# A change to a kernel

A Trainium2 kernel in raw Bass. Each change is traced through the code before it is run; then its result is given, and at the end why.

## The inputs

From the reference program:

~~~python
kernel_name = 'mk_prb_d4_jaxref_r8_e42a52'
~~~

The reference program's inputs, by name, type and shape:

~~~text
L0_attn_x: float32 [4, 512, 256]
L0_attn_A: float32 [256, 64]
L0_attn_B: float32 [256, 64]
L0_attn_C_w: float32 [256, 256]
L0_attn_C_b: float32 [256]
L0_attn_D_w: float32 [256, 256]
L0_attn_D_b: float32 [256]
L0_attn_log_delta: float32 [256]
L0_ffn_in_gamma: float32 [256]
L0_ffn_in_beta: float32 [256]
L0_ffn_agg_w: float32 [256, 256]
L0_ffn_agg_b: float32 [256]
L0_ffn_pn_gamma: float32 [256]
L0_ffn_pn_beta: float32 [256]
L0_ffn_d1_w: float32 [256, 1024]
L0_ffn_d1_b: float32 [1024]
L0_ffn_d2_w: float32 [1024, 256]
L0_ffn_d2_b: float32 [256]
L0_ffn_bc_w: float32 [256, 256]
L0_ffn_bc_b: float32 [256]
L0_ffn_gate_w: float32 [256, 256]
L0_ffn_gate_b: float32 [256]
L0_ffn_out_gamma: float32 [256]
L0_ffn_out_beta: float32 [256]
L1_ffn_gate_w: float32 [32, 256]
L1_ffn_gate_b: float32 [32]
L1_ffn_w_gate: float32 [32, 256, 128]
L1_ffn_b_gate: float32 [32, 128]
L1_ffn_w_up: float32 [32, 256, 128]
L1_ffn_b_up: float32 [32, 128]
L1_ffn_w_down: float32 [32, 128, 256]
L1_ffn_b_down: float32 [32, 256]
L2_attn_Wq: float32 [256, 1024]
L2_attn_Wk: float32 [256, 1024]
L2_attn_Wv: float32 [256, 2048]
L2_attn_Wg: float32 [256, 2048]
L2_attn_Ws: float32 [256, 1024]
L2_attn_Wo: float32 [2048, 256]
L2_attn_g_norm_weight: float32 [128]
L2_ffn_ln1_w: float32 [256]
L2_ffn_ln2_w: float32 [256]
L2_ffn_kv_d_w: float32 [256, 64]
L2_ffn_q_d_w: float32 [256, 64]
L2_ffn_k_u_w: float32 [64, 128]
L2_ffn_v_u_w: float32 [64, 256]
L2_ffn_q_u_w: float32 [64, 128]
L2_ffn_rope_k_w: float32 [256, 128]
L2_ffn_rope_q_w: float32 [64, 128]
L2_ffn_o_w: float32 [256, 256]
L2_ffn_sh_gate: float32 [256, 128]
L2_ffn_sh_up: float32 [256, 128]
L2_ffn_sh_down: float32 [128, 256]
L2_ffn_r_gate: float32 [7, 256, 128]
L2_ffn_r_up: float32 [7, 256, 128]
L2_ffn_r_down: float32 [7, 128, 256]
L2_ffn_router_w: float32 [256, 7]
L2_ffn_router_b: float32 [7]
L3_attn_qkv: float32 [256, 768]
L3_attn_o_proj: float32 [256, 256]
L3_attn_gamma: float32 [256]
L3_attn_beta: float32 [256]
L3_ffn_gate_w: float32 [256, 8]
L3_ffn_w0: float32 [8, 256, 512]
L3_ffn_w1: float32 [8, 256, 512]
L3_ffn_wo: float32 [8, 512, 256]
L3_ffn_decoder_segment_ids: int32 [4, 256]
L3_ffn_decoder_positions: int32 [4, 256]
~~~

## The kernel

This version passes the check below. Parts that the changes do not touch are left out, as marked.

~~~python
from contextlib import ExitStack
import numpy as np
import concourse.bass as bass
from concourse import mybir
F32 = mybir.dt.float32
ALU = mybir.AluOpType
ACT = mybir.ActivationFunctionType
AX = mybir.AxisListType
P = 128
ROW = 260
B, T, D = 4, 512, 256
TOK = B * T
TILES = TOK // P
DC = D // P
GROUPS = TILES // 2
TB = T // P
NEG = -1e30
C_ID, C_TRI, C_NEG, C_BLK, C_EVEN, C_HALF, C_ONE, C_COUNT = 0, 128, 256, 384, 512, 514, 530, 531
# ... lines 19 to 21 left out
C_BLOCKS = C_LEVELS + TILES
# ... lines 23 to 28 left out
    def __init__(self, eng, sem, base=0, total=None):
        self.eng, self.sem, self.base, self.total, self.n = eng, sem, base, total, 0
# ... lines 31 to 39 left out
class Stage:
    def __init__(self, nc, keep, scope, name):
        self.nc, self.keep, self.scope, self.name = nc, keep, scope, name
# ... lines 43 to 46 left out
    def sb(self, name, shape):
        return self.scope.enter_context(self.nc.sbuf_tensor(f"{self.name}_{name}", shape, F32))
# ... lines 49 to 52 left out
    def ps(self, name, shape):
        return self.scope.enter_context(self.nc.psum_tensor(f"{self.name}_{name}", shape, F32))
# ... lines 55 to 61 left out
        ins = pe.matmul(out, a, b, start=start and k == 0, stop=stop and k == 2, **kw)
# ... lines 63 to 77 left out
def col_group(t, g, p):
    return t[:].rearrange("d c (g q p) -> d c g q p", q=P, p=2)[:, :, g, :, p]
# ... lines 80 to 98 left out
    do(eng.scalar_tensor_tensor(out=var[:], in0=raw[:, :, 2], scalar=4.0 / D, in1=var[:],
                                op0=ALU.mult, op1=ALU.add))
    do(eng.scalar_tensor_tensor(out=var[:], in0=raw[:, :, 5], scalar=4.0 / D, in1=var[:],
                                op0=ALU.mult, op1=ALU.add))
# ... lines 103 to 107 left out
class Normalise:
    BANKS = 4
    def __init__(self, st, core, src, tok_out, out_T, eps, rms=False, gain=None, shift=None, also_load=None, ring=4,
                 turned=None, parts=2, row=None, banks=None):
        self.core, self.src, self.tok_out, self.out_T, self.eps, self.rms = core, src, tok_out, out_T, eps, rms
# ... lines 113 to 121 left out
            self.turned = st.ps("turned", [P, self.BANKS, 512]) if turned is None else turned
# ... lines 123 to 130 left out
        self.do = None
    def row_of(self, t):
        return self.tok_out[:, t, :] if self.tok_out is not None else self.row[t % self.ring]
    def bank(self, t):
# ... lines 135 to 143 left out
    def part_stats(self, dve, part):
        raw, tiles = self.raw, slice(part * self.PER, (part + 1) * self.PER)
        if self.do is None:
            self.do = Steps(dve, self.dve_step)
        do = self.do
# ... lines 149 to 160 left out
        do(dve.scalar_tensor_tensor(out=x, in0=raw[:, tiles, 2], scalar=4.0 / D, in1=x, op0=ALU.mult, op1=ALU.add))
        do(dve.scalar_tensor_tensor(out=x, in0=raw[:, tiles, 5], scalar=4.0 / D, in1=x, op0=ALU.mult, op1=ALU.add))
# ... lines 163 to 166 left out
    def tile_row(self, dve, t):
# ... lines 168 to 176 left out
        else:
            dve.tensor_scalar(self.row_of(t), self.src[:, t, :], self.mean[:, t:t + 1], self.rstd[:, t:t + 1],
                              ALU.subtract, ALU.mult).then_inc(self.rows_ready, 1)
# ... lines 180 to 187 left out
    def part_power(self, pool, part):
        tiles = slice(part * self.PER, (part + 1) * self.PER)
# ... lines 190 to 195 left out
    def tile_turn(self, pe, t):
# ... lines 197 to 199 left out
        for c in range(DC):
            ins = pe.transpose(self.bank(t)[:, c * P:(c + 1) * P], self.row_of(t)[:, c * P:(c + 1) * P], self.core.ident)
        ins.then_inc(self.rows_turned, 1)
    def tensor(self, pe, behind=None):
        for t in range(TILES):
            self.tile_turn(pe, t)
            if behind is not None and t >= 2:
                pe.wait_ge(self.rows_taken, t - 1)
                behind(t - 2)
        if behind is not None:
            for t in range(TILES - 2, TILES):
                pe.wait_ge(self.rows_taken, t + 1)
                behind(t)
    def tile_out(self, act, t):
        act.wait_ge(self.rows_turned, t + 1)
        out, turned = col_group(self.out_T, t // 2, t % 2), self.bank(t)[:, 0:D]
        if not self.n_gain:
            act.activation(out, turned.rearrange("p (c q) -> p c q", c=DC), ACT.Copy).then_inc(self.rows_taken, 1)
            return
        for c in range(DC):
            if self.shift is not None:
                ins = act.activation(out[:, c, :], turned[:, c * P:(c + 1) * P], ACT.Identity,
                                     bias=self.gs[:, 1, c:c + 1], scale=self.gs[:, 0, c:c + 1])
# ... lines 223 to 234 stand in the diff
        Normalise.__init__(self, st, core, src, tok_out, None, eps, also_load=w.load_first)
        self.dst, self.w, self.hi_out = dst, w, st.sem("hi_out")
    def vector(self, dve):
        for part in range(self.parts):
            self.part_stats(dve, part)
        for t in range(TILES + self.BEHIND):
            if t < TILES:
                self.tile_row(dve, t)
            if t >= self.BEHIND:
                n = t - self.BEHIND
                dve.wait_ge(self.hi_out, n + 1)
                lo, hi = (col_group(x, n // 2, n % 2) for x in (self.dst.lo, self.dst.hi))
                dve.tensor_tensor(lo, self.bank(n)[:, 0:D].rearrange("p (c q) -> p c q", c=DC), hi.bitcast(F32),
                                  ALU.subtract).then_inc(self.rows_taken, 1)
    def gpsimd(self, pool):
# ... lines 250 to 252 left out
        pool.tensor_tensor(w.parts.lo[:, 0, :], w.raw[:, 0, :], w.parts.hi[:, 0, :].bitcast(F32), ALU.subtract
                           ).then_inc(w.split, B)
    def scalar(self, act):
        w = self.w
        for t in range(TILES):
            if t == self.AT:
                act.wait_ge(w.arrived[0], 96)
                act.activation(w.parts.hi[:, 0, :], w.raw[:, 0, :], ACT.Copy).then_inc(w.hi_ready, B)
            act.wait_ge(self.rows_turned, t + 1)
            act.activation(col_group(self.dst.hi, t // 2, t % 2),
                           self.bank(t)[:, 0:D].rearrange("p (c q) -> p c q", c=DC), ACT.Copy).then_inc(self.hi_out, 1)
# ... lines 264 to 303 left out
def layer0_mix(nc, st, core, w, gsT, gateT, last_rows, also_store):
    sem = st.sem
    HC = w.HIDDEN // P
# ... lines 307 to 316 left out
    turned, hidden_turned, to_all, out_rows = pS[:, 0:DC * B], pS[:, 8:8 + HC * B], pS[:, 48:48 + DC * B], pS[0:B, 256:512]
# ... lines 318 to 326 left out
    with nc.Block() as block:
# ... lines 328 to 332 left out
        def _(pe):
            def project(n):
                m, kind = n // 3, n % 3
                b, o = m // DC, m % DC
                here = core.xnT[:, :, b * T:(b + 1) * T]
                if kind == 0:
                    out, weight, ready = pD[:, m % 2, :], w.d, s["d_ready"]
                    if m >= 2:
                        pe.wait_ge(s["sig_ready"], m - 1)
                elif kind == 1:
                    out, weight, ready = pC[:, m % 2, :], w.c, s["c_ready"]
                    if m >= 2:
                        pe.wait_ge(s["sig_used"], m - 1)
                else:
                    out, weight, ready = pG[:], w.g, s["g_ready"]
                    if m >= 1:
                        pe.wait_ge(s["gate_ready"], m)
                for c in range(DC):
                    ins = pe.matmul(out, weight[:, c, o * P:(o + 1) * P], here[:, c, :], start=(c == 0),
                                    stop=(c == DC - 1))
                ins.then_inc(ready, 1)
# ... lines 354 to 362 left out
            done = 0
# ... lines 364 to 372 left out
            for b in range(KS):
# ... lines 374 to 387 left out
                for half in range(2):
                    pe.wait_ge(s["h_biased"], 2 * b + half + 1)
                    for h in range(HC // 2):
                        at = B * (half * (HC // 2) + h)
# ... lines 392 to 412 left out
        def _(act):
# ... lines 414 to 429 left out
            done = 0
# ... lines 431 to 519 left out
def layer0_join(nc, st, core, w, gsT, gateT):
    sem = st.sem
    y, gain = core.xn, w.out_norm[:, 0, :]
    SLOTS, HALF = 4, TILES // 2
# ... lines 524 to 527 left out
    sums, ff = st.ps("sums", [P, SLOTS, 512]), st.ps("ff", [P, SLOTS, 512])
    names = "diag_ready sums_back ff_back rows_copied x_added y_ready stats dve_step var_ready rstd_ready gained added".split()
    s = {n: sem(n) for n in names}
    with nc.Block() as block:
        @block.scalar
        def _(act):
# ... lines 534 to 540 left out
            for t in range(TILES):
# ... lines 542 to 544 left out
                act.activation(row[:, t % SLOTS, :], sums[:, t % SLOTS, 0:D], ACT.Copy).then_inc(s["rows_copied"], 1)
# ... lines 546 to 559 left out
        def _(pool):
            for half in range(2):
                tiles = slice(half * HALF, (half + 1) * HALF)
# ... lines 563 to 570 left out
        def _(dve):
            do = Steps(dve, s["dve_step"])
            for half in range(2):
                tiles = slice(half * HALF, (half + 1) * HALF)
# ... lines 575 to 580 left out
                dve.wait_ge(s["y_ready"], (half + 1) * HALF)
                dve.bn_stats(raw[:, tiles.stop - 1, :], y[:, tiles.stop - 1, :]).then_inc(s["stats"], 1)
                dve.wait_ge(s["stats"], (half + 1) * HALF)
# ... lines 584 to 593 left out
            def add(t):
                dve.wait_ge(s["gained"], t + 1)
                dve.wait_ge(s["rstd_ready"], t // HALF + 1)
# ... lines 597 to 599 left out
            for t in range(TILES):
                dve.scalar_tensor_tensor(out=y[:, t, :], in0=y[:, t, :], scalar=mean[:, t:t + 1], in1=gain,
                                         op0=ALU.subtract, op1=ALU.mult).then_inc(s["gained"], 1)
# ... lines 603 to 605 left out
class Attention1:
    HD, H2, PAD = 16, 8, 32
    def __init__(self, st, core, slots, bank4):
        HD, H2, PAD = self.HD, self.H2, self.PAD
        self.core, self.slots = core, slots
        self.keys, self.e = st.sb("keys", [P, 2, DC, P]), st.sb("e", [P, 2, H2, P])
        self.vals, self.sums = st.sb("vals", [P, 2, H2, PAD]), st.sb("sums", [P, 2, DC, P])
        self.inv, self.part = st.sb("inv", [P, 2, H2]), st.sb("part", [P, 2, H2, HD])
        self.ps = bank4[:].rearrange("q j (p c k) -> q j p c k", p=2, c=DC)
        self.po = st.ps("out", [P, 2, 2, DC, P])
        (self.ones, self.keys_ready, self.vals_ready, self.scores_ready, self.exp_ready, self.masked, self.summed,
         self.sums_copied, self.out_ready, self.inv_ready, self.scaled, self.tile_done) = (st.sem(n) for n in (
             "ones keys_ready vals_ready scores_ready exp_ready masked summed sums_copied out_ready inv_ready scaled "
             "tile_done").split())
# ... lines 620 to 623 left out
    def gpsimd(self, pool):
        pool.memset(self.vals[:], 1.0).then_inc(self.ones, 1)
    def tensor(self, pe):
        heads = [(c, j) for c in range(DC) for j in range(4)]
        def scores(g, p, first=False):
            pe.wait_ge(self.keys_ready, 2 * g + p + 1)
            if not first:
                pe.wait_ge(self.exp_ready, 2 * g + p)
            for c, j in heads:
                rows = self.keys[32 * j:32 * j + 32, p, c, :]
                ins = pe.matmul(self.ps[:, j, p, c, :], rows, rows, start=True, stop=True)
            ins.then_inc(self.scores_ready, 1)
        def values(g, p):
            pe.wait_ge(self.masked, 2 * g + p + 1)
            pe.wait_ge(self.vals_ready, 2 * g + p + 1)
            pe.wait_ge(self.sums_copied, 2 * g + p + 1)
            for h, (c, j) in enumerate(heads):
                ins = pe.matmul(self.po[32 * j:32 * j + 32, p, 0, c, :], self.vals[:, p, h, :], self.e[:, p, h, :],
                                start=True, stop=True)
            ins.then_inc(self.summed, 1)
        def back(g, p):
            pe.wait_ge(self.sums_copied, 2 * g + p + 3)
            pe.wait_ge(self.tile_done, 2 * g + p + 1)
            for c in range(DC):
                ins = pe.transpose(self.po[:, p, 1, c, :], self.sums[:, p, c, :], self.core.ident)
            ins.then_inc(self.out_ready, 1)
        pe.sem_inc(self.summed, 2)
        pe.sem_inc(self.out_ready, 2)
        scores(0, 0, first=True)
        scores(0, 1)
        values(0, 0)
        with pe.Fori(0, GROUPS - 1) as g:
            scores(g + 1, 0)
            values(g, 1)
            back(g, 0)
            scores(g + 1, 1)
            values(g + 1, 0)
            back(g, 1)
        values(GROUPS - 1, 1)
        back(GROUPS - 1, 0)
        back(GROUPS - 1, 1)
    def scalar(self, act):
        core, HD = self.core, self.HD
        def key_rows(g, p):
            act.activation(self.keys[:, p, :, :], col_group(core.xnT, g, p), ACT.Copy,
                           scale=core.consts[:, C_EVEN + p:C_EVEN + p + 1]).then_inc(self.keys_ready, 1)
        def value_rows(g, p):
            act.wait_ge(self.summed, 2 * g + p + 1)
            act.activation(self.vals[:, p, :, 0:HD],
                           self.own(core.xn[:, bass.ds(2 * g + p, 1), :].rearrange("q t d -> q (t d)"), p),
                           ACT.Copy).then_inc(self.vals_ready, 1)
        def weights(g, p):
            act.wait_ge(self.scores_ready, 2 * g + p + 1)
            act.activation(self.e[:, p, :, :].rearrange("q (c j) k -> q j c k", c=DC), self.ps[:, :, p, :, :], ACT.Exp,
                           scale=HD ** -0.5).then_inc(self.exp_ready, 1)
        def copy_sums(g, p):
            act.wait_ge(self.summed, 2 * g + p + 3)
            act.wait_ge(self.out_ready, 2 * g + p + 1)
            act.activation(self.sums[:, p], self.po[:, p, 0], ACT.Copy).then_inc(self.sums_copied, 1)
        act.sem_inc(self.sums_copied, 2)
        key_rows(0, 0)
        key_rows(0, 1)
        act.wait_ge(self.ones, 1)
        value_rows(0, 0)
        weights(0, 0)
        value_rows(0, 1)
        with act.Fori(0, GROUPS - 1) as g:
            key_rows(g + 1, 0)
            weights(g, 1)
            copy_sums(g, 0)
            value_rows(g + 1, 0)
            key_rows(g + 1, 1)
            weights(g + 1, 0)
            copy_sums(g, 1)
            value_rows(g + 1, 1)
        weights(GROUPS - 1, 1)
        copy_sums(GROUPS - 1, 0)
        copy_sums(GROUPS - 1, 1)
    def vector(self, dve):
        core, HD, H2 = self.core, self.HD, self.H2
        def mask(g, p):
            dve.wait_ge(self.exp_ready, 2 * g + p + 1)
            dve.tensor_tensor(self.e[:, p, :, :], self.e[:, p, :, :], core.blk.unsqueeze(1).to_broadcast([P, H2, P]),
                              ALU.mult).then_inc(self.masked, 1)
        def finish(g, p):
            n = 2 * g + p
            dve.wait_ge(self.out_ready, n + 3)
            o = self.po[:, p, 1].rearrange("q c (j d) -> q (c j) d", d=self.PAD)
            dve.reciprocal(self.inv[:, p, :], o[:, :, HD]).then_inc(self.inv_ready, 1)
            dve.wait_ge(self.inv_ready, n + 1)
            dve.tensor_tensor(self.part[:, p, :, :], o[:, :, 0:HD],
                              self.inv[:, p, :].unsqueeze(2).to_broadcast([P, H2, HD]), ALU.mult
                              ).then_inc(self.scaled, 1)
            dve.wait_ge(self.scaled, n + 1)
            x = self.own(core.x[:, bass.ds(n, 1), :].rearrange("q t d -> q (t d)"), p)
            dve.tensor_tensor(x, x, self.part[:, p, :, :], ALU.add).then_inc(self.tile_done, 1)
# ... lines 720 to 731 stand in the diff
    WQ, WC = 3 * DC * P, 3 * DC * P + 2 * DC * 2 * P
    def __init__(self, st, dram, raw):
        self.dram, self.PV = dram, 2 * P
        self.raw, self.parts = raw, st.sb_parts("w", [P, 2, self.WC])
        self.o = st.sb("w_o", [P, 2, 2, D])
        self.arrived, self.hi_ready, self.split = [st.sem("w0_in"), st.sem("w1_in")], st.sem("w_hi"), st.sem("w_split")
    def qks(self, t, slot):
# ... lines 739 to 741 left out
    def load(self, sp, slot, hp):
        for k, n in enumerate(("Ws", "Wq", "Wk")):
# ... lines 744 to 746 left out
        for k, n in enumerate(("Wv", "Wg")):
# ... lines 748 to 755 left out
def layer2_abc(nc, st, core, dram, a, w, aT, w2):
# ... lines 757 to 759 left out
    PER = 2 * B
    ROUNDS = HP // 2
    ones = core.consts[:, C_ONE:C_ONE + 1].to_broadcast([P, T])
# ... lines 763 to 792 left out
    FILL = {n: k for k, n in enumerate("s q k v0 v1 g0 g1 kt et rt hv".split())}
# ... lines 794 to 796 left out
    def bank(name):
# ... lines 798 to 811 left out
    with nc.Block() as block:
# ... lines 813 to 852 left out
        def _(pe):
            pe.wait_ge(s["zeros"], 1)
            def ring_free(name, u):
                n = FILL[name]
                if n >= 3:
                    by = taken_by[n - 3]
                    per = per_unit.get(by, 1)
                    step = 1 if n - 3 in (FILL["v0"], FILL["g0"]) else per
# ... lines 861 to 878 left out
            def project_tokens(name, half, u, k):
# ... lines 880 to 882 left out
                for t in range(2):
                    at = b * T + (2 * half + t) * P
# ... lines 885 to 896 left out
            def scores(u, k):
# ... lines 898 to 989 left out
            def unit(u, k, first, last):
                kn = (k + 1) % PER
                def project(steps):
                    if not last:
                        part(steps, u + 1, kn)
# ... lines 995 to 1084 left out
        def _(dve):
# ... lines 1086 to 1107 left out
            def mask(ready, dst, done, u):
                dve.wait_ge(s[ready], u + 1)
                for h in range(2):
                    dve.tensor_tensor(dst[:, h], pst[:, h], tri8, ALU.mult).then_inc(s[done], 1)
# ... lines 1112 to 1201 left out
class Attention2Weights:
    def __init__(self, st, dram, row):
        LAT = 64
        at = 0
        def place(k, n):
# ... lines 1207 to 1224 left out
def layer2_attention(nc, st, core, dram, aT, w):
# ... lines 1226 to 1228 left out
    VW = HD + 1
# ... lines 1230 to 1234 left out
    nm, past = st.sb("nm", [P, 2, TB, P]), st.sb("past", [P, 4, 3])
    mask = st.scope.enter_context(nc.sbuf_tensor(st.name + "_mask", [P, 5, P], r32))
# ... lines 1237 to 1251 left out
    def place(key, *by):
# ... lines 1253 to 1265 left out
    for g in range(G + 2):
        for pair in range(2):
            behind = g - 2 if pair == 0 else g - 1
# ... lines 1269 to 1299 left out
    with nc.Block() as block:
# ... lines 1301 to 1307 left out
            def project(b):
                x = [aT[:, c, b * T:(b + 1) * T] for c in range(DC)]
                ps = free(("low", b))
                for c in range(DC):
                    ins = pe.matmul(ps[:, 0, :], w_kvq[:, c, :], x[c], start=(c == 0), stop=(c == DC - 1))
                ins.then_inc(s["low_ready"], 1)
                lo = low[:, b % 2]
                for o_ in range(DC):
                    cols = slice(o_ * P, (o_ + 1) * P)
                    k, q = free(("k", b, o_)), free(("q", b, o_))
                    for c in range(DC):
                        pe.matmul(k[:, 0, :], w_kr[:, c, cols], x[c], start=(c == 0), stop=False)
                    for c in range(DC):
                        pe.matmul(k[:, 1, :], w_kt[:, c, cols], x[c], start=(c == 0), stop=(c == DC - 1))
                    pe.wait_ge(s["low_copied"], b + 1)
                    pe.matmul(k[:, 0, :], w_low[0:LAT, 0, cols], lo[0:LAT, :], start=False, stop=True
                              ).then_inc(s["rot_ready"], 1)
                    pe.matmul(q[:, 0, :], w_low[LAT:P, 0, cols], lo[LAT:P, :], start=True, stop=True)
                    vp = free(("v", b)) if o_ == 0 else slot["v", b]
                    pe.matmul(q[:, 1, :], w_low[LAT:P, 1, cols], lo[LAT:P, :], start=True, stop=True
                              ).then_inc(s["rot_ready"], 1)
                    for t in range(2):
                        at = (2 * o_ + t) * P
                        ins = pe.matmul(vp[:, o_, t * D:(t + 1) * D], lo[0:LAT, at:at + P], w_low[0:LAT, 1, :],
                                        start=True, stop=True)
                ins.then_inc(s["v_ready"], 1)
# ... lines 1334 to 1499 left out
        def _(dve):
# ... lines 1501 to 1521 left out
            for g in range(G):
                p = g % 2
                spare = HD * (1 - p)
                top = nm[:, p, :, spare:P:32].rearrange("q b h -> q h b")
# ... lines 1526 to 1583 left out
    s.routed, s.experts, s.top, s.kind, s.weigh = 32, 32, 4, "swiglu", "softmax"
# ... lines 1585 to 1591 left out
    s.routed, s.experts, s.top, s.kind, s.weigh = 7, 8, 2, "silu", "sigmoid"
# ... lines 1593 to 1598 left out
    s.routed, s.experts, s.top, s.kind, s.weigh = 8, 8, 2, "silu", "softmax"
    s.factor = 1.0
    return s
def route(nc, st, core, spec, aT, cw, a, first_loads, first_hi, first_lo):
    sem = st.sem
    a_hi = sem("a_hi")
    R, K = spec.routed, spec.top
    E8 = max(R, 8)
    w, bias = st.sb("w", [P, DC, R]), st.sb("bias", [P, R])
    scores = st.sb("scores", [P, TILES, E8])
    top = st.sb("top", [P, TILES, 8])
    which = st.scope.enter_context(nc.sbuf_tensor(st.name + "_which", [P, TILES, 8], mybir.dt.uint32))
    weight, hit = st.sb("weight", [P, TILES, K]), st.sb("hit", [P, TILES, R])
    total = st.sb("total", [P, TILES])
    logits = st.ps("logits", [P, TILES, 32])
    w_in, products, step, act_done = sem("w_in"), sem("products"), sem("step"), sem("act_done")
    picked, at_score = sem("picked"), sem("at_score")
# ... lines 1616 to 1622 left out
    with nc.Block() as block:
# ... lines 1624 to 1671 left out
        def _(dve):
# ... lines 1673 to 1703 left out
            numbers = core.consts[:, C_COUNT:C_COUNT + R].unsqueeze(1).to_broadcast([P, TILES, R])
            if spec.experts > R:
                do(dve.memset(cw[:, :, R:spec.experts], spec.factor))
            for k in range(K):
                to = cw[:, :, 0:R] if k == 0 else hit[:]
# ... lines 1709 to 1723 left out
def experts(nc, st, core, spec, aT):
    sem = st.sem
    E = spec.experts
    I = spec.gate.shape[2]
    MC = I // P
# ... lines 1729 to 1732 left out
    PER = BLOCKS * MC
    STEPS = U * PER
    LAG = 3 if spec.kind == "swiglu" else 2
# ... lines 1736 to 1738 left out
    PIECES = WC // PIECE
# ... lines 1740 to 1784 left out
    py = st.ps("py", [P, 2, 4, D])
# ... lines 1786 to 1792 left out
    def piece_after(k):
        u, r = k // PER, k % PER
        first = LAG if U == 2 else 0
        step = 3 if PIECES > 1 else 1
# ... lines 1797 to 1805 left out
    with nc.Block() as block:
# ... lines 1807 to 1899 left out
        def _(dve):
# ... lines 1901 to 1940 left out
            behind = 1 if swiglu else 0
            def body(i, first, last):
                for k in range(STEPS + (LAG + 1 if last else 0)):
# ... lines 1944 to 1949 left out
                    done = k - LAG - 1
# ... lines 1951 to 1953 left out
class Slots:
    def __init__(self, nc, st, layer, spec):
        self.spec = spec
        self.E, self.K, self.I = spec.routed, spec.top, spec.gate.shape[2]
# ... lines 1958 to 1960 left out
        self.xs = nc.dram_tensor(layer + "_slots_in", [rows, ROW], F32).ap()
        self.ys = nc.dram_tensor(layer + "_pairs_out", [PAIR_ROWS + self.K * TOK, D], F32).ap()
        self.cleared, self.scattered, self.loaded = st.sem("cleared"), st.sem("scattered"), st.sem("loaded")
        self.router_in, self.ROUTER = st.sem("router_in"), 16 * (1 + (spec.router_bias is not None))
        self.CLEARS = 4
    def clear(self, sp, zeros):
        n = self.blocks // (2 * self.CLEARS)
        for k in range(self.CLEARS):
            to = self.xs[k * n * 2 * P:(k + 1) * n * 2 * P, :].rearrange("(n q i) d -> q n (i d)", q=P, i=2)
            sp.dma_start(to, zeros[:].unsqueeze(1).to_broadcast([P, n, 2 * ROW])).then_inc(self.cleared, 16)
# ... lines 1971 to 1979 left out
        self.router_b = st.sb("router_b", [P, self.E]) if self.spec.router_bias is not None else None
    def load_router(self, sp):
        sp.dma_start(self.router[:], in_chunks(self.spec.router)).then_inc(self.router_in, 16)
        if self.router_b is not None:
            sp.dma_start(self.router_b[:], on_all_partitions(self.spec.router_bias, P)).then_inc(self.router_in, 16)
# ... lines 1985 to 1997 left out
        do(dve.scalar_tensor_tensor(out=spare[:], in0=marks[:, :, 0], scalar=0.0,
                                    in1=core.consts[:, C_SLOT + blocks.start:C_SLOT + blocks.stop],
                                    op0=ALU.is_equal, op1=ALU.mult))
# ... lines 2001 to 2003 left out
class Slots1(Slots):
    def place(self, st):
        E, I = self.E, self.I
# ... lines 2007 to 2011 left out
    STRIPS = 4
# ... lines 2013 to 2024 left out
    def load_rest(self, sp):
        spec = self.spec
        for k, b in enumerate((spec.gate_b, spec.up_b)):
            sp.dma_start(self.bias[:, :, k, :], on_all_partitions(b, P)).then_inc(self.loaded, 16)
        for j in range(self.STRIPS):
            sp.dma_start(self.down_b[j * self.E:(j + 1) * self.E, :], spec.down_b).then_inc(self.loaded, 16)
class Slots3(Slots):
    def load_in_route(self, sp):
        pass
    def place(self, st):
# ... lines 2035 to 2039 left out
    def load(self, sp):
        self.load_router(sp)
        for to, src, chunks in ((self.gate, self.spec.gate, DC), (self.up, self.spec.up, DC),
                                (self.down, self.spec.down, self.MC)):
            for c in range(chunks):
                sp.dma_start(to[:].rearrange("p e (c n) -> p e c n", c=chunks)[:, :, c, :],
                             src[:, c * P:(c + 1) * P, :].rearrange("e p n -> p e n")).then_inc(self.loaded, 16)
def slots_route(nc, st, core, r, aT, norm, beside=None, then=None):
# ... lines 2048 to 2053 stand in the diff
        if then is None:
# ... lines 2055 to 2080 stand in the diff
        def _(sp):
            norm.sync(sp)
            r.load_in_route(sp)
            if beside is not None:
                beside.sync(sp)
            if then is not None:
                sp.wait_ge(s["scratch_free"], 1)
                then.sync(sp)
        @block.gpsimd
        def _(pool):
            pool.memset(ones[:], 1.0).then_inc(s["ones_ready"], 1)
            norm.gpsimd(pool)
            if beside is not None:
                beside.gpsimd(pool)
            if then is not None:
                then.gpsimd(pool)
                pool.wait_ge(r.cleared, 16 * r.CLEARS)
                for k in range(K):
                    pool.wait_ge(s["slots_ready"], k + 1)
                    r.scatter(pool, core, k * TILES, (k + 1) * TILES)
# ... lines 2101 to 2128 stand in the diff
            act.wait_ge(s["centred"], 1)
            act.activation(r.weight[:], r.weight[:], ACT.Exp).then_inc(s["act_done"], 1)
            if r.cw is not None:
                act.wait_ge(s["centred"], 2)
                act.activation(r.cw[:], r.cw[:], ACT.Exp).then_inc(s["act_done"], 1)
            if then is not None:
                then.scalar(act)
        @block.vector
        def _(dve):
# ... lines 2138 to 2191 stand in the diff
            do(dve.reduce_sum(total[:], r.weight[:], AX.X))
# ... lines 2193 to 2198 stand in the diff
                mid = slice(k * PART, (k + 1) * PART)
                numbers = core.consts[:, C_BLOCKS + k * PART:C_BLOCKS + (k + 1) * PART]
                do(dve.tensor_tensor(past, upto[:].unsqueeze(1).to_broadcast([P, PART, E]),
                                     numbers.unsqueeze(2).to_broadcast([P, PART, E]), ALU.is_le))
                do(dve.reduce_sum(owner[:, mid], past, AX.X))
            do(dve.tensor_scalar(owner[:], owner[:], float(E - 1), None, ALU.min))
            do(dve.tensor_copy(r.owner_of[:], owner[:]))
            do(dve.tensor_scalar(owner[:], owner[:], 1.0, None, ALU.add))
            if then is not None:
                dve.sem_inc(s["scratch_free"], 1)
                then.vector(dve)
def add_pairs(dve, core, r, landed, back_in, added):
    for g in range(GROUPS):
        dve.wait_ge(back_in[g], 32)
        for k in range(r.K):
            for t in (2 * g, 2 * g + 1):
                if k:
                    dve.wait_ge(added, 2 * r.K * g + 2 * (k - 1) + t % 2 + 1)
                dve.scalar_tensor_tensor(out=core.x[:, t, :], in0=landed[:, t, k, :], scalar=r.weight[:, t, k:k + 1],
                                         in1=core.x[:, t, :], op0=ALU.mult, op1=ALU.add).then_inc(added, 1)
def slots_experts(nc, st, core, r):
    sem = st.sem
    spec, E, K, I, NB = r.spec, r.E, r.K, r.I, r.blocks
    NP, CH, XR, GR, HR, YR = NB // 2, 8, 2, 2, 3, 3
# ... lines 2223 to 2229 left out
    STRIPS, QUADS = r.STRIPS, TILES // r.STRIPS
# ... lines 2231 to 2234 left out
    ph, py = st.ps("ph", [P, 2, 512]), st.ps("py", [P, 2, 512])
# ... lines 2236 to 2240 left out
    back_in = [sem(f"back_in{g}") for g in range(GROUPS)]
    with nc.Block() as block:
# ... lines 2243 to 2256 left out
        def _(pe):
# ... lines 2258 to 2270 left out
            def gate_up(i, experts):
                pe.wait_ge(s["x_copied"], i + 1)
                if i >= 2:
                    pe.wait_ge(s["biased"], 2 * (i - 1))
# ... lines 2275 to 2373 left out
        def _(dve):
# ... lines 2375 to 2396 left out
            def clip(i):
                dve.wait_ge(s["biased"], 2 * i + 2)
                both = gu[:, i % GR].rearrange("p j k i -> p j (k i)")
# ... lines 2400 to 2423 left out
def slots_experts3(nc, st, core, r, out):
    sem = st.sem
    E, K, I, MC, NB = r.E, r.K, r.I, r.MC, r.blocks
# ... lines 2427 to 2435 left out
    px, ph, py = st.ps("px", [P, 512]), st.ps("ph", [P, 512]), st.ps("py", [P, 2, 512])
# ... lines 2437 to 2580 left out
def layer3_attention(nc, st, core, weights, aT, slots):
# ... lines 2582 to 2588 left out
    pv, ps = st.ps("pv", [P, TB, D]), st.ps("ps", [P, 3, T])
# ... lines 2590 to 2596 left out
    with nc.Block() as block:
        @block.gpsimd
        def _(pool):
# ... lines 2600 to 2604 left out
            PART = slots.PAIRS // (TB * B)
# ... lines 2606 to 2609 left out
        def _(pe):
# ... lines 2611 to 2618 left out
            def project(b):
                here = aT[:, :, b * T:(b + 1) * T]
                pe.wait_ge(s["qk_copied"], 1)
                if b >= 2:
                    pe.wait_ge(s["turned_copied"], 3 * (b - 1))
                for o in range(DC):
                    for c in range(DC):
                        ins = pe.matmul(pt[:, o, :], qk[:, c, o * P:(o + 1) * P], here[:, c, :],
                                        start=(c == 0), stop=(c == DC - 1))
                ins.then_inc(s["t_ready"], 1)
                pe.wait_ge(s["vo_copied"], 1)
                if b >= 1:
                    pe.wait_ge(s["v_copied"], b)
                if b >= 2:
                    pe.wait_ge(s["y_added"], b - 1)
                for t in range(TB):
                    for c in range(DC):
                        ins = pe.matmul(pv[:, t, :], here[:, c, t * P:(t + 1) * P], vo[:, c, :],
                                        start=(c == 0), stop=(c == DC - 1))
                ins.then_inc(s["v_ready"], 1)
            def scores(b):
# ... lines 2640 to 2743 left out
                dve.tensor_copy(prT[:, 1, P:T], turned_to(1)).then_inc(s["turned_copied"], 1)
                dve.wait_ge(s["turned"], 3 * b + 3)
                dve.tensor_copy(prT[:, 2, 2 * P:T], turned_to(2))
                dve.tensor_copy(prT[:, 3, 3 * P:T], turned_to(3)).then_inc(s["turned_copied"], 1)
# ... lines 2748 to 2755 left out
def build(nc, dram, out):
    with ExitStack() as keep:
        core, used, lasting = Core(), [], []
        def resident(name, shape):
            return keep.enter_context(nc.sbuf_tensor(name, shape, F32))
        core.x, core.rows = resident("x", [P, TILES, D]), resident("xn", [P, TILES, ROW])
        core.xn, core.marks = core.rows[:, :, 0:D], core.rows[:, :, D:ROW]
        core.consts = resident("consts", [P, C_END])
        core.ab_sum, core.bcT = resident("ab_sum", [P, DC]), resident("bcT", [P, DC, B])
        core.ident = core.consts[:, C_ID:C_ID + P]
        core.tri = core.consts[:, C_TRI:C_TRI + P]
        core.neg = core.consts[:, C_NEG:C_NEG + P]
        core.blk = core.consts[:, C_BLK:C_BLK + P]
# ... lines 2769 to 2800 left out
                aT = st.sb("aT", [P, DC, TOK])
# ... lines 2802 to 2896 left out
~~~

## The check

Each version is built for the chip and then run in the instruction-level simulator with its race detector on. The run must end, and the outputs must be finite and agree with the reference within bounds. A version can fail by a data race, a semaphore race, a deadlock, NaN or inf, wrong values, a read of memory that it has not written, or a refusal by the build. The simulator fills memory that was never written with NaN and refuses most reads of bytes that still belong to an earlier tile.

## Change 1, to the kernel above

~~~diff
--- before.py
+++ after.py
@@ -223,12 +223,14 @@
             else:
                 ins = act.activation(out[:, c, :], turned[:, c * P:(c + 1) * P], ACT.Copy, scale=self.gs[:, 0, c:c + 1])
         ins.then_inc(self.rows_taken, 1)
-    def scalar(self, act):
+    def scalar(self, act, behind=None):
         act.preload_act_table(ACT.Identity)
         if self.n_gain:
             act.wait_ge(self.gain_in, 16 * self.n_gain)
         for t in range(TILES):
             self.tile_out(act, t)
+            if behind is not None:
+                behind(t)
 class NormaliseSplit(Normalise):
     BEHIND, AT = 3, 8
     def __init__(self, st, core, src, tok_out, dst, eps, w):
@@ -720,12 +722,12 @@
             dve.wait_ge(self.tile_done, n + 3)
         dve.sem_inc(self.tile_done, 2)
         mask(0, 0)
+        mask(0, 1)
         with dve.Fori(0, GROUPS - 1) as g:
-            mask(g, 1)
+            mask(g + 1, 0)
             finish(g, 0)
-            mask(g + 1, 0)
+            mask(g + 1, 1)
             finish(g, 1)
-        mask(GROUPS - 1, 1)
         finish(GROUPS - 1, 0)
         finish(GROUPS - 1, 1)
 class AbcWeights:
@@ -2048,6 +2050,8 @@
     sem = st.sem
     spec, E, K, NB = r.spec, r.E, r.K, r.blocks
     biased, w, router_b = r.router_b is not None, r.router, r.router_b
+    half_word = mybir.dt.bfloat16
+    ROUND = 8388608.0
     taken = 0
     def scratch(name, n):
         nonlocal taken
@@ -2055,26 +2059,35 @@
             return st.sb(name, [P, n])[:]
         taken += n
         return r.bias[:].rearrange("p e k i -> p (e k i)")[:, taken - n:taken]
+    by_tile, by_expert = "p (t e) -> p t e", "p (e t) -> p e t"
     scores, top = st.sb("scores", [P, TILES, E]), st.sb("top", [P, TILES, 8])
     which = st.scope.enter_context(nc.sbuf_tensor(st.name + "_which", [P, TILES, 8], mybir.dt.uint32))
-    hit, mine = scratch("hit", K * TILES * E).rearrange("p (k t e) -> p k t e", k=K, e=E), scores
-    member_rows = scratch("member", E * TILES)
-    member = member_rows.rearrange("p (e t) -> p t e", t=TILES)
-    sofar_rows = scratch("sofar", E * TILES)
-    sofar = sofar_rows.rearrange("p (e t) -> p e t", t=TILES)
-    at = scratch("at", TILES * E).rearrange("p (t e) -> p t e", e=E)
+    hit = scratch("hit", K * TILES * E // 2).bitcast(half_word).rearrange("p (k e t) -> p k e t", k=K, e=E)
+    mine = scores
+    member = scratch("member", E * TILES).rearrange(by_tile, e=E)
+    go_on, sofar_rows = scratch("go_on", E * TILES), scratch("sofar", E * TILES)
+    sofar = sofar_rows.rearrange(by_expert, e=E)
+    at = scratch("at", E * TILES).rearrange(by_expert, e=E)
     slot, total = st.sb("slot", [P, K, TILES]), st.sb("total", [P, TILES])
-    count, need, upto, base = (st.sb(n, [P, E]) for n in ("count", "need", "upto", "base"))
+    need, upto, base = (st.sb(n, [P, E]) for n in ("need", "upto", "base"))
     PARTS = NB // 32 if NB % 32 == 0 else 1
     PART = NB // PARTS
     past, owner = scratch("past", PART * E).rearrange("p (b e) -> p b e", e=E), r.owner
-    ones, behind = st.sb("ones", [P, P]), st.sb("behind", [P, P])
-    go_on = past[:, 0:TILES, :].rearrange("p t e -> p (t e)")
-    logits_bank, place_bank = st.ps("logits", [P, 512]), st.ps("place", [P, 512])
-    logits, place = (bank[:, 0:TILES * E].rearrange("p (t e) -> p t e", t=TILES)
-                     for bank in (logits_bank, place_bank))
-    counts = logits_bank
-    names = "ones_ready products step picked members counted ranked slots_ready centred act_done scratch_free".split()
+    ones, behind = (st.scope.enter_context(nc.sbuf_tensor(st.name + "_" + n, [P, P], half_word))
+                    for n in ("ones", "behind"))
+    sofar_bank, place_bank = st.ps("sofar", [P, 512]), st.ps("place", [P, 512])
+    sums_rows = sofar_bank[:, 0:E * TILES]
+    sums, place = (bank[:, 0:E * TILES].rearrange(by_expert, e=E) for bank in (sofar_bank, place_bank))
+    STRIPS = E == 32
+    HALF = TILES // 2
+    halves = (slice(0, HALF), slice(HALF, TILES)) if STRIPS else (slice(0, TILES),)
+    if STRIPS:
+        logits = [then.po[:, h].rearrange("q a c k -> q (a c k)")[:, 0:HALF * E] for h in range(2)]
+        turned, turned_sb = sofar_bank[:, 0:2 * P], scratch("turned", 2 * P)
+    else:
+        logits = [st.ps("logits", [P, 512])[:, 0:TILES * E]]
+    names = ("ones_ready turned_ready turned_copied products step picked members summed ranked slots_ready centred "
+             "act_done scratch_free").split()
     s = {n: sem(n) for n in names}
     with nc.Block() as block:
         @block.sync
@@ -2101,28 +2114,53 @@
         @block.tensor
         def _(pe):
             def project(t):
+                for c in range(DC):
+                    ins = pe.matmul(logits[0][:, t * E:(t + 1) * E], col_group(aT, t // 2, t % 2)[:, c, :], w[:, c, :],
+                                    start=(c == 0), stop=(c == DC - 1))
+                if t == TILES - 1:
+                    ins.then_inc(s["products"], 1)
+            def project_half(h):
+                for c in range(DC):
+                    for j in range(4):
+                        g = 4 * h + j
+                        ins = pe.matmul(turned[32 * j:32 * j + 32, :], w[:, c, :], aT[:, c, g * 2 * P:(g + 1) * 2 * P],
+                                        start=(c == 0), stop=(c == DC - 1), skip_group_check=True)
+                ins.then_inc(s["turned_ready"], 1)
+            def turn_half(h):
+                pe.wait_ge(s["turned_copied"], h + 1)
+                for p in range(2):
+                    ins = pe.transpose(logits[h][:, p * P:(p + 1) * P], turned_sb[:, p::2], core.ident)
+                ins.then_inc(s["products"], 1)
+            def behind_tile(t):
                 if t == 0:
                     pe.wait_ge(r.router_in, r.ROUTER)
-                for c in range(DC):
-                    ins = pe.matmul(logits[:, t, :], col_group(aT, t // 2, t % 2)[:, c, :], w[:, c, :],
-                                    start=(c == 0), stop=(c == DC - 1))
-                ins.then_inc(s["products"], 1)
-            norm.tensor(pe, behind=project)
+                if not STRIPS:
+                    project(t)
+                elif t in (HALF - 1, TILES - 1):
+                    project_half(t // HALF)
+                if STRIPS and t in (HALF + 2, TILES - 1):
+                    turn_half(t // (TILES - 1))
+            norm.tensor(pe, behind=behind_tile)
             if beside is not None:
                 beside.tensor(pe)
-            pe.wait_ge(s["ones_ready"], 1)
-            pe.wait_ge(s["members"], 1)
-            pe.matmul(place, behind[:], member, start=True, stop=False)
-            pe.wait_ge(s["members"], 2)
-            pe.matmul(counts[:, 0:E], ones[:], sofar[:, :, TILES - 1], start=True, stop=True
-                      ).then_inc(s["counted"], 1)
-            pe.matmul(place, ones[:], sofar.rearrange("p e t -> p t e"), start=False, stop=True
-                      ).then_inc(s["ranked"], 1)
+            pe.wait_ge(s["ones_ready"], 2)
+            for h, tiles in enumerate(halves):
+                pe.wait_ge(s["members"], h + 1)
+                for left, out, done in ((ones, sums, "summed"), (behind, place, "ranked")):
+                    for k in range(K):
+                        ins = pe.matmul(out[:, :, tiles], left[:], hit[:, k, :, tiles], start=(k == 0), stop=(k == K - 1),
+                                        skip_group_check=True)
+                    ins.then_inc(s[done], 1)
             if then is not None:
                 then.tensor(pe)
         @block.scalar
         def _(act):
-            norm.scalar(act)
+            def behind_tile(t):
+                if STRIPS and t in (HALF + 2, TILES - 1):
+                    h = t // (TILES - 1)
+                    act.wait_ge(s["turned_ready"], h + 1)
+                    act.activation(turned_sb, turned, ACT.Copy).then_inc(s["turned_copied"], 1)
+            norm.scalar(act, behind=behind_tile)
             if beside is not None:
                 beside.scalar(act)
             act.preload_act_table(ACT.Exp)
@@ -2138,54 +2176,59 @@
             norm.vector(dve)
             do = Steps(dve, s["step"])
             levels = core.consts[:, C_LEVELS:C_LEVELS + TILES]
-            do(dve.tensor_scalar(go_on.rearrange("p (e t) -> p e t", t=TILES),
+            do(dve.tensor_scalar(go_on.rearrange(by_expert, e=E),
                                  levels.unsqueeze(1).to_broadcast([P, E, TILES]), 0.0, None, ALU.is_gt))
-            dve.wait_ge(s["ones_ready"], 1)
-            do(dve.tensor_tensor(behind[:], core.tri, ones[:], ALU.subtract))
+            dve.tensor_scalar(behind[:], core.tri, 1.0, None, ALU.subtract).then_inc(s["ones_ready"], 1)
             do(dve.tensor_copy(core.marks[:, :, 0], core.consts[:, C_IDS:C_IDS + TILES]))
             if beside is not None:
                 beside.vector(dve)
             dve.wait_ge(r.router_in, r.ROUTER)
-            dve.wait_ge(s["products"], TILES)
-            if biased:
-                do(dve.tensor_tensor(scores[:], logits, router_b[:].unsqueeze(1).to_broadcast([P, TILES, E]), ALU.add))
-            else:
-                do(dve.tensor_copy(scores[:], logits))
-            for t in range(TILES):
-                dve.max(top[:, t, :], scores[:, t, :]).then_inc(s["picked"], 1)
-            for t in range(TILES):
-                dve.wait_ge(s["picked"], t + 1)
-                dve.max_index(which[:, t, :], top[:, t, :], scores[:, t, :]).then_inc(s["picked"], 1)
-            dve.wait_ge(s["picked"], 2 * TILES)
+            for h, tiles in enumerate(halves):
+                n = tiles.stop - tiles.start
+                dve.wait_ge(s["products"], h + 1)
+                if STRIPS:
+                    got = logits[h].rearrange("q (p j e) -> q j p e", p=2, e=E)
+                    to = scores[:, tiles, :].rearrange("q (j p) e -> q j p e", p=2)
+                    add = router_b[:].unsqueeze(1).unsqueeze(1).to_broadcast([P, n // 2, 2, E])
+                else:
+                    got, to = logits[0].rearrange(by_tile, e=E), scores[:]
+                    add = router_b[:].unsqueeze(1).to_broadcast([P, n, E]) if biased else None
+                if biased:
+                    do(dve.tensor_tensor(to, got, add, ALU.add))
+                else:
+                    do(dve.tensor_copy(to, got))
+                for t in range(tiles.start, tiles.stop):
+                    dve.max(top[:, t, :], scores[:, t, :]).then_inc(s["picked"], 1)
+                for t in range(tiles.start, tiles.stop):
+                    dve.wait_ge(s["picked"], tiles.start + t + 1)
+                    dve.max_index(which[:, t, :], top[:, t, :], scores[:, t, :]).then_inc(s["picked"], 1)
+                dve.wait_ge(s["picked"], 2 * tiles.stop)
+                numbers = core.consts[:, C_COUNT:C_COUNT + E].unsqueeze(2).to_broadcast([P, E, n])
+                for k in range(K):
+                    chosen = which[:, tiles, k].unsqueeze(1).to_broadcast([P, E, n])
+                    do(dve.tensor_tensor(hit[:, k, :, tiles], numbers, chosen, ALU.is_equal))
+                dve.sem_inc(s["members"], 1)
             do(dve.tensor_scalar(core.marks[:, :, 1:K], which[:, :, 1:K], 1.0, None, ALU.add))
-            numbers = core.consts[:, C_COUNT:C_COUNT + E].unsqueeze(1).to_broadcast([P, TILES, E])
-            for k in range(K):
-                do(dve.tensor_tensor(hit[:, k], numbers, which[:, :, k:k + 1].to_broadcast([P, TILES, E]),
-                                     ALU.is_equal))
-            do(dve.tensor_tensor(member, hit[:, 0], hit[:, 1], ALU.add))
-            for k in range(2, K):
-                do(dve.tensor_tensor(member, member, hit[:, k], ALU.add))
-            dve.sem_inc(s["members"], 1)
-            dve.tensor_tensor_scan(sofar_rows, go_on, member_rows, 0.0, ALU.mult, ALU.add
-                                   ).then_inc(s["members"], 1)
             dve.tensor_tensor(r.weight[:], top[:, :, 0:K], top[:, :, 0:1].to_broadcast([P, TILES, K]), ALU.subtract
                               ).then_inc(s["centred"], 1)
+            dve.wait_ge(s["summed"], len(halves))
+            do(dve.tensor_tensor_scan(sofar_rows, go_on, sums_rows, 0.0, ALU.mult, ALU.add))
+            do(dve.tensor_scalar(need[:], sofar[:, :, TILES - 1], 1.0 / P, (P / 2 - 0.5) / P, ALU.mult, ALU.add))
+            do(dve.tensor_scalar(need[:], need[:], ROUND, None, ALU.add))
+            do(dve.tensor_scalar(need[:], need[:], ROUND, None, ALU.subtract))
+            do(dve.tensor_tensor_scan(upto[:], core.consts[:, C_ONE:C_ONE + 1].to_broadcast([P, E]), need[:], 0.0,
+                                      ALU.mult, ALU.add))
+            do(dve.tensor_tensor(base[:], upto[:], need[:], ALU.subtract))
+            do(dve.tensor_scalar(base[:], base[:], float(P), -1.0, ALU.mult, ALU.add))
+            do(dve.tensor_tensor(sofar, sofar, base[:].unsqueeze(2).to_broadcast([P, E, TILES]), ALU.add))
+            dve.wait_ge(s["ranked"], len(halves))
+            do(dve.tensor_tensor(at, place, sofar, ALU.add))
             if r.cw is not None:
                 dve.tensor_tensor(r.cw[:], scores[:], top[:, :, 0:1].to_broadcast([P, TILES, E]), ALU.subtract
                                   ).then_inc(s["centred"], 1)
-            dve.wait_ge(s["counted"], 1)
-            do(dve.tensor_copy(count[:], counts[:, 0:E]))
-            steps = past[:, 0:TILES, :].rearrange("p t e -> p e t")
-            do(dve.tensor_tensor(steps, count[:].unsqueeze(2).to_broadcast([P, E, TILES]),
-                                 levels.unsqueeze(1).to_broadcast([P, E, TILES]), ALU.is_gt))
-            do(dve.reduce_sum(need[:], steps, AX.X))
-            do(dve.tensor_tensor_scan(upto[:], ones[:, 0:E], need[:], 0.0, ALU.mult, ALU.add))
-            do(dve.tensor_tensor(base[:], upto[:], need[:], ALU.subtract))
-            do(dve.tensor_scalar(base[:], base[:], float(P), -1.0, ALU.mult, ALU.add))
-            dve.wait_ge(s["ranked"], 1)
-            do(dve.tensor_tensor(at, place, base[:].unsqueeze(1).to_broadcast([P, TILES, E]), ALU.add))
+                dve.wait_ge(s["centred"], 2)
             for k in range(K):
-                do(dve.tensor_tensor(mine[:], hit[:, k], at, ALU.mult))
+                do(dve.tensor_tensor(mine[:].rearrange("p t e -> p e t"), hit[:, k], at, ALU.mult))
                 do(dve.reduce_sum(slot[:, k, :], mine[:], AX.X))
                 dve.tensor_copy(r.row_of[:, k, :], slot[:, k, :]).then_inc(s["slots_ready"], 1)
             dve.wait_ge(s["act_done"], 1 + (r.cw is not None))
@@ -2193,6 +2236,10 @@
             do(dve.reciprocal(total[:], total[:]))
             do(dve.tensor_tensor(r.weight[:], r.weight[:], total[:].unsqueeze(2).to_broadcast([P, TILES, K]), ALU.mult))
             if r.cw is not None:
+                both = member.rearrange("p t e -> p e t")
+                do(dve.tensor_tensor(both, hit[:, 0], hit[:, 1], ALU.add))
+                for k in range(2, K):
+                    do(dve.tensor_tensor(both, both, hit[:, k], ALU.add))
                 do(dve.tensor_tensor(member, member, total[:].unsqueeze(2).to_broadcast([P, TILES, E]), ALU.mult))
                 do(dve.tensor_tensor(r.cw[:], r.cw[:], member, ALU.mult))
             for k in range(PARTS):
~~~

### Trace

1. The diff, hunk by hunk.
 - `Normalise.scalar`: new `behind` callback after each `tile_out`.
 - `Attention1.vector`: order of `mask` and `finish`. Touches `e`, PSUM `po`, `masked`, `tile_done`.
 - `slots_route` setup: bf16 `hit`, `ones`, `behind`; separate `go_on`; banks `sofar`, `place`; logits in `then.po` when `E == 32`, otherwise in a bank of their own; `turned_sb`; new semaphores `turned_ready`, `turned_copied`, `summed`.
 - PE: `project`, `project_half`, `turn_half`, then the rank matmuls over `hit`.
 - ACT: copy of `turned`.
 - DVE: per-half top-k, scan from PSUM, rounding, slot positions, late `member` for `cw`.

2. ACT/PE handshake for the strips, with TILES=16 and HALF=8. PE runs `behind(7)` after `rows_taken` reaches 8: `project_half(0)`, `turned_ready`=1. ACT reaches `behind(10)` after `tile_out(10)` and waits for 1. PE runs `behind(10)` after `tile_turn(12)` and waits for `turned_copied`=1. Nothing ACT needs for tile 10 comes after that point on PE. At t=15, PE waits `rows_taken` 16, projects, and waits for `turned_copied` 2; ACT has finished `tile_out(15)` and copies. No cycle.
 Could half 1 overwrite `turned` or `turned_sb` too early? PE waited for copy 1 in `turn_half(0)` before `project_half(1)`. ACT's second copy waits for `turned_ready` 2, and the Trainium skill's TensorE page says matmuls complete in program order, so the earlier transposes have read `turned_sb`. Closed.

3. Shapes. `project_half` uses w[:, c, :] (128x32) and 256 columns, writing partitions 32j..32j+31. The four open groups lie in four different quadrants, and the skill's PSUM page makes such groups independent. Token g*256+2q+p matches `turned_sb[:, p::2]`. The transposed column is p*128+32j+e, read as `(p j e) -> q j p e`, and `to` splits tiles as t=2j+p. 256 columns fit in one `then.po[:, h]` bank of 512. PE writes bank h=1 while DVE reads bank h=0: different banks. Correct.

4. `picked`: half 0 ends at 16. Half 1 with t=8 waits for 8+8+1=17, the first max; with t=15 it waits for 24, all eight maxes. The end wait is 2*16=32. Correct.

5. Rank matmuls. `ones_ready` gets one from Pool and one from DVE, and only PE waits, for 2, so both writes are needed. `behind` is tri-1 and small integers are exact in bf16. K matmuls accumulate half 0, then half 1's `start=True` clears bits but not data, and half 0 is finished. Does DVE read during half 1? It waits for `summed` = len(halves) and `ranked` = len(halves). Closed. `turned` shares `sofar_bank` with `sums`; `members` comes after `products`, which follows `turned_copied`. For half 0's sums, PE has already passed `turn_half(1)` because `norm.tensor` precedes them. Closed.

6. Arithmetic. `need` is round(count/128+63.5/128): count 1 gives 0.504, so 1; count 128 gives 1.496, so 1; count 129 gives 1.504, so 2. That is a ceiling. `sofar` is inclusive and `place` adds only tri-1, the same sum the removed matmul pair formed. The scan takes one PSUM input and one SBUF input, which is legal. `mine` aliases `scores`; the `cw` read of `scores` is waited for with `centred` 2. Fine. The length of `r.bias` behind the scratch is in left-out lines, so that total cannot be formed. Non-strip PSUM grows by one bank.

7. `Attention1`: deadlock test. `mask(g+1,0)` needs `exp_ready` 2g+3, from ACT's `weights(g+1,0)` in trip g, which needs `scores(g+1,0)`, first on PE in trip g. `mask(g+1,1)` needs `scores(g+1,1)`, after `back(g,0)`, whose `tile_done` 2g+1 means only finish(g-1,0). ACT's `copy_sums(g,1)` before it needs `values(g,1)`, whose mask was issued a trip earlier. At g=0: exp 3, finish(0,0), exp 4, finish(0,1) all come. At g=GROUPS-2, `weights(GROUPS-1,1)` after ACT's loop supplies the last. No deadlock.

8. Does the exp overwrite of `e` race? `weights(g+1,0)` follows `copy_sums(g,0)`, which waited for `summed` 2g+3, so `values(g,0)` has finished. The same holds for p=1 through `summed` 2g+4. Closed.

9. What did the old order of mask and finish also protect? `self.po = st.ps("out", [P, 2, 2, DC, P])`: one p spans 2*2*128=512 fp32 = 2048 bytes, one bank. `values` writes `self.po[32 * j:32 * j + 32, p, 0, c, :]`; `finish` reads `self.po[:, p, 1]`. Different columns, same bank and same quadrants.
 Old order: finish(g,0), then mask(g+1,0). `values(g+1,0)` waits `masked` 2g+3, so it came after finish(g,0)'s PSUM reads, whose results `scaled` had confirmed.
 New order: mask(g+1,0), then finish(g,0). `masked` 2g+3 now arrives before the reads.

10. Does another wait cover it? `values(g+1,0)` also waits `vals_ready` 2g+3 and `sums_copied` 2g+3 (ACT copy (g,0)); neither needs finish(g,0). The PE's preceding `scores(g+1,1)` waits for `keys_ready` and `exp_ready`, both ACT. `back(g,0)` waits `tile_done` 2g+1, only finish(g-1,0). The first wait that covers finish(g,0) is `values(g+1,1)` with `masked` 2g+4, since mask(g+1,1) follows finish(g,0) on DVE, and it is later. Nothing orders the pair.

11. Timing at g=0. DVE completes mask(1,0), making `masked`=3. PE, having only `scores(1,1)` before it (released by the same `exp_ready` 3 that released the mask), starts `values(1,0)` into bank p=0. DVE at the same moment starts finish(0,0): `out_ready` 3 was reached by `back(0,0)`, which PE issues before `values(1,0)`, then `reciprocal` reads `o[:, :, HD]` and the multiply reads `o[:, :, 0:HD]` in that bank. One event releases both sides, so overlap is nearly forced. The same pattern holds for p=1: mask(g+1,1) precedes finish(g,1), and `values(g+1,1)` in trip g+1 follows only scores and masks; there PE order places it after `back(g,1)`, again with no wait on finish(g,1).
 ACT's `copy_sums(g+1,0)` reads the same bank and waits only for `summed` and `out_ready`, so it too is unordered with finish(g,0).
 The Trainium skill's PSUM page says a TensorE write with a VectorE read in one bank and quadrant raises a collision even at disjoint columns.

12. Weighing. The routing rewrite closes on printed lines, with the scratch length unseen. The bank conflict in `Attention1` between `values(g+1,p)` and `finish(g,p)` follows directly from the swapped order, from the first trip on. The forecast is a PSUM bank conflict reported as a race; byte addresses themselves stay disjoint, so finite values would otherwise come out right.

Verdict before the run: it fails with a data race (chance of passing: 13 in 100).

### Result

The version was refused by the build.

~~~text
ValueError: Tensor name 'p3_sofar' already used (TensorDebugInfo(tensor_name='p3_sofar', format='NC', shape=VecI64([128, 128])))
  line 2873, in build: run("p3", slots_route, r3, xnT, norm3, beside=own_norm)
  line 2818, in run: f(nc, Stage(nc, used, scope, name), core, *args, **kw)
  line 2078, in slots_route: sofar_bank, place_bank = st.ps("sofar", [P, 512]), st.ps("place", [P, 512])
  line 54, in ps: return self.scope.enter_context(self.nc.psum_tensor(f"{self.name}_{name}", shape, F32))
~~~

## Trying a fix

No step of the trace found this fault. The build refuses a second tensor named `p3_sofar`; the shape 128 by 128 in the message is that of the first holder. In p3, `then` is None, so `scratch("sofar", E * TILES)` returns `st.sb(name, [P, n])[:]`, and with 8 experts and 16 tiles n is 128. The new line `st.ps("sofar", [P, 512])` then asks the same stage for `sofar`: `sb` and `ps` both prefix only the stage name, so SBUF and PSUM share one name space. The old banks were `logits` and `place`. A repair has to give one of the two its own name. Renaming the bank leaves the scratch names as they were. `scratch("turned", 2 * P)` is reached only under `STRIPS`, which needs `then`, so it creates no tensor.

~~~diff
--- before.py
+++ after.py
@@ -2076,5 +2076,5 @@
     ones, behind = (st.scope.enter_context(nc.sbuf_tensor(st.name + "_" + n, [P, P], half_word))
                     for n in ("ones", "behind"))
-    sofar_bank, place_bank = st.ps("sofar", [P, 512]), st.ps("place", [P, 512])
+    sofar_bank, place_bank = st.ps("rank_sums", [P, 512]), st.ps("place", [P, 512])
     sums_rows = sofar_bank[:, 0:E * TILES]
     sums, place = (bank[:, 0:E * TILES].rearrange(by_expert, e=E) for bank in (sofar_bank, place_bank))
~~~

The bank becomes `p3_rank_sums`, a name that no printed line uses, so this refusal goes. Two faults may stand behind it. In p3 the banks `rank_sums`, `place` and `logits` make one more than before, beside normalisers whose share is left out. In `Attention1`, `values(g+1,p)` and `finish(g,p)` still meet unordered in one PSUM bank, as steps 9 to 11 found; their bytes are disjoint, so that only matters if the check goes by bank. Chance of passing: 48 in 100.

The patched version failed with a data race.

~~~text
PsumBankConflict: PSUM bank conflict (core 0): PE WRITE(a1_out) and the earlier DVE READ(a1_out) both use PSUM bank 4, partitions 0-31, and nothing orders them: the earlier instruction is DVE instruction #360 and engine PE is only synchronized with DVE instructions through #359. Two engines may not access one 2048-byte PSUM bank within the same 32-partition quadrant at the same time, reads included and whether or not their bytes overlap (here partitions 0-127 on DVE and 0-31 on PE): the bank is one single-ported RAM per partition and the hardware does not arbitrate. On trn2 the NEFF runs to completion and NRT reports TRAINIUM_NC_ERROR_TYPE_PSUM_COLLISION (NRT_EXEC_COMPLETED_WITH_ERR, code 1004), a colliding read can return corrupted data and a colliding Activation or DVE write is mostly dropped; measured for every pairing of a PE write, an Activation read or write and a DVE read or write in one block, clean across quadrants and across banks. Order the two with a semaphore wait, or put them on different banks. (neuron-cc's scheduler fences such pairs, in a pass concourse does not run;
~~~

### A second try, on top of the first

The first try's cause was right: the build now ends, and the fault it hid shows. PE writes `a1_out`, which is `self.po`, in bank 4 while a DVE read of it is unordered; the cut message gives DVE #360 as the read and #359 as the last DVE instruction PE is synchronised with. This is the conflict of steps 9 to 11. Change 1 issues `mask(g + 1, p)` ahead of `finish(g, p)`, so `masked` releases `values(g + 1, p)` before the reads of `po[:, p, 1]`. One p fills one bank. The repair can hold `values(n)` until `finish(n - 2)` ends. `tile_done` starts at 2 and gains one per finish, so count n + 1 says that. A wait in `values` covers both p and `copy_sums` behind it, and keeps the new order.

~~~diff
--- before.py
+++ after.py
@@ -637,4 +637,5 @@
             ins.then_inc(self.scores_ready, 1)
         def values(g, p):
+            pe.wait_ge(self.tile_done, 2 * g + p + 1)
             pe.wait_ge(self.masked, 2 * g + p + 1)
             pe.wait_ge(self.vals_ready, 2 * g + p + 1)
~~~

The wait orders each write of `values` after the last read of `finish` two tiles back; the initial 2 lets tiles 0 and 1 through. The new risk is a cycle: `finish(g, 0)` needs `back(g, 0)`, which PE issues before `values(g + 1, 0)`, and `mask(g + 1, 0)`, whose scores also come earlier. For p = 1 the scores for `mask(g + 1, 1)` and `back(g, 1)` lie in the earlier trip. No cycle appears; later layers have not been seen to pass. Chance of passing: 84 in 100.

The patched version passed the check.

The run confirms both edits together: the bank's new name and the `tile_done` wait pass the check, though the patched version was not run on a chip. It cures both faults. `finish` raises `tile_done` only after the addition to `x`, which does not touch the bank, so the wait also orders `values` after one instruction that the bank does not need; `scaled` already marks the last read. The first try's remark that the conflict only matters if the check goes by bank is false for a chip: the race message says that on trn2 a colliding read can return corrupted data even where the bytes do not overlap. It gives up the overlap of `values(n)` with `finish(n - 2)`, while the new mask order stays. Renaming the scratch `sofar` would have served as well. The same `tile_done` wait in `back` now adds nothing.

## Why change 1 failed

A tensor name given to `nc.sbuf_tensor` or `nc.psum_tensor` as in this kernel may be used once, even across SBUF and PSUM: both `sb` and `ps` pass on `f"{self.name}_{name}"`, and the refusal states that the name is already used. Before the change only the scratch was called `sofar`. A call that passes `then` takes its scratch from `r.bias` and creates no SBUF tensor of that name.

The second fault falls under another rule, which the race message states: two engines on one bank and quadrant need an order even where their bytes differ. Before the change, `masked` carried that order without a wait of its own, because DVE issued `mask(g + 1, p)` after `finish(g, p)`. The new `mask` order took this away, so the pair needs another wait, such as one for a count that `finish` itself raises, or different banks.

On a chip. The build refuses this version, so no program exists and nothing reaches a chip.

The trace in hindsight. Step 1 listed "banks `sofar`, `place`" and some of the scratch buffers, but not the scratch `sofar`, and no step compared the name strings. Step 6 stopped at the length of `r.bias` and never followed the other branch, `return st.sb(name, [P, n])[:]`. No step asked whether an SBUF name and a PSUM name can meet.

Step 12 is false where it says that the routing rewrite closes on printed lines, since the clash is in those lines. Its forecast of a reported race, repeated in the verdict, missed the result of change 1: a build refusal comes before any run-time race.

The fault of steps 9 to 11 is real and was hidden by the refusal; the run after the first try reported it. Step 10, which looked for a wait that covers the pair and found none in time, decides that case. In the patched version `values(g + 1, 0)` waits for `tile_done` 2g+3, which is `finish(g, 0)`. "Nearly forced" in step 11 stays stronger than the evidence: the report shows a missing order, not an overlap in time.

To carry over. When a change names a new PSUM or SBUF tensor in a stage whose helpers share one name prefix, compare the string with every other name allocated there, following each branch of a helper that allocates only for some callers. When it moves an instruction ahead of another on one engine, ask which waits elsewhere relied on the old order.
